# A change to a kernel

A Trainium2 kernel in raw Bass. Each change is traced through the code before it is run; then its result is given, and at the end why.

## The inputs

From the reference program:

~~~python
kernel_name = 'mk_xattn_ffn_d1_seqx_r8_8c0a59'
~~~

The reference program's inputs, by name, type and shape:

~~~text
x: float32 [32, 64, 128]
ctx_1024: float32 [32, 64, 128]
L0_xattn_Wq: float32 [128, 128]
L0_ffn_gate_W: float32 [128, 8]
L0_ffn_W1: float32 [8, 128, 256]
L0_ffn_b1: float32 [8, 256]
L0_ffn_W2: float32 [8, 256, 128]
L0_ffn_b2: float32 [8, 128]
~~~

## The kernel

This version passes the check below. Lines that stand in the diff are not repeated here, as marked.

~~~python
import concourse.bass as bass
from concourse import mybir
from contextlib import ExitStack
fp32 = mybir.dt.float32
fp16 = mybir.dt.float16
i32 = mybir.dt.int32
ALU = mybir.AluOpType
ACT = mybir.ActivationFunctionType
AX = mybir.AxisListType
class Chain:
    def __init__(self, engine, semaphore, base=0):
        self.engine, self.semaphore, self.base, self.count = engine, semaphore, base, 0
    def mark(self, instruction):
        instruction.then_inc(self.semaphore, 1)
        self.count += 1
    def wait(self):
        self.engine.wait_ge(self.semaphore, self.base + self.count)
    def link(self, instruction):
        self.mark(instruction)
        self.wait()
def xattn_moe(nc, x, ctx, wq, gate_w, w1, b1, w2, b2, out):
    P = 128
    BATCH, SEQ, D = x.shape
    E, _, HID = w1.shape
    TOKENS = BATCH * SEQ
    TILES = TOKENS // P
    TG = 4
    GROUPS = TILES // TG
    GT = TG * P
    C = HID // P
    EPS = 1e-5
# ... lines 32 to 44 stand in the diff
            return stack.enter_context(nc.sbuf_tensor(name, shape, dt))
        def bank(name):
            return stack.enter_context(nc.psum_tensor(name, [P, 512], fp32))
        def sem(name):
            return stack.enter_context(nc.semaphore(name))
        x_sb = sb("x_sb", [P, TILES, D])
        ctx_sb = sb("ctx_sb", [P, TG, D])
        wq_sb = sb("wq_sb", [P, D])
        gate_sb = sb("gate_sb", [P, E])
        b1_rows = sb("b1_rows", [E * C, P])
        b2_rows = sb("b2_rows", [NB2, D])
        w1_sb = sb("w1_sb", [P, E, HID])
        w2_sb = sb("w2_sb", [P, E, C, D])
        ident = sb("ident", [P, P])
        ident16 = sb("ident16", [P, P], fp16)
        mask = sb("mask", [P, P])
        restart = sb("restart", [P, TG, E])
# ... lines 62 to 68 stand in the diff
        w2_lo = sb("w2_lo", [P, E, C, D], fp16)
        gate_hi = sb("gate_hi", [P, E], fp16)
        gate_lo = sb("gate_lo", [P, E], fp16)
        b2_cat = sb("b2_cat", [NB2, D], fp16)
        stats = sb("stats", [P, TILES, 6])
        mv = sb("mv", [P, TILES, 2])
        rstd = sb("rstd", [P, TILES])
        xn = sb("xn", [P, TG, D])
        xnT = sb("xnT", [P, TG, P])
        ctxT = sb("ctxT", [P, TG, P])
        gT = sb("gT", [P, TG, P])
        neg_s = sb("neg_s", [P, TG, P])
        neg_max = sb("neg_max", [P, TG])
        probs = sb("probs", [P, TG, P])
        row_sum = sb("row_sum", [P, TG])
        inv_sum = sb("inv_sum", [P, TG])
        probsT = sb("probsT", [P, TG, P])
        uT = sb("uT", [P, TG, P])
        x1 = sb("x1", [P, TG, D])
        stats2 = sb("stats2", [P, TG, 6])
        mv2 = sb("mv2", [P, TG, 2])
        var2 = sb("var2", [P, TG])
        rstd2 = sb("rstd2", [P, TG])
        xf = sb("xf", [P, TG, D])
        logits = sb("logits", [P, TG, E])
        top8 = sb("top8", [P, TG, 8])
        below = sb("below", [P, TG, E])
        gate_exp = sb("gate_exp", [P, TG, E])
        is_second = sb("is_second", [P, TG, E])
        nth = sb("nth", [P, TG, E])
        one_above = sb("one_above", [P, TG])
        above = sb("above", [P, TG, E])
        chosen = sb("chosen", [P, TG, E])
        sum_two = sb("sum_two", [P, TG])
        sum_all = sb("sum_all", [P, TG])
        inv_two = sb("inv_two", [P, TG])
        weight = sb("weight", [P, TG, E])
        weight_y = sb("weight_y", [P, TG, E])
        weight_cat = sb("weight_cat", [P, TG, NB2], fp16)
        weight_catT = sb("weight_catT", [NB2, TG, P], fp16)
# ... lines 109 to 128 stand in the diff
        probs_ready, probsT_ps, probsT_ready = sem("probs_ready"), sem("probsT_ps"), sem("probsT_ready")
        uT_ps, uT_ready, attn_ps = sem("uT_ps"), sem("uT_ready"), sem("attn_ps")
        x1_ready, var2_ready, rstd2_ready = sem("x1_ready"), sem("var2_ready"), sem("rstd2_ready")
        xf_ready, xfT_ps, xhi_ready, xlo_ready = sem("xf_ready"), sem("xfT_ps"), sem("xhi_ready"), sem("xlo_ready")
        base_ready = sem("base_ready")
# ... lines 134 to 140 stand in the diff
        def tiles(t):
            return t[:, :].rearrange("p (t n) -> p t n", n=P)
        def over(ap, n):
# ... lines 144 to 169 stand in the diff
                next_context(g + 2)
                store(g)
            store(GROUPS - 2)
            store(GROUPS - 1)
# ... lines 174 to 190 stand in the diff
            def score_product(a):
                pe.wait_ge(gT_ready, a + 1)
                pe.wait_ge(ctxT_ready, a + 1)
                for t in range(TG):
# ... lines 195 to 202 stand in the diff
                    last = nc.tensor.matmul(tiles(psC)[:, t, :], ctx_sb[:, t, :], probsT[:, t, :],
                                            start=True, stop=True)
                last.then_inc(uT_ps, 1)
            def value_product(a, first):
                pe.wait_ge(uT_ready, a + 1)
                if not first:
                    pe.wait_ge(b2_added, a)
                for t in range(TG):
# ... lines 211 to 218 stand in the diff
                    o = psB[:, t * E:(t + 1) * E]
                    hi, lo = (v[:, a, t * P:(t + 1) * P] for v in (x_hi, x_lo))
                    nc.tensor.matmul(o, hi, gate_hi[:, :], start=True, stop=False)
                    nc.tensor.matmul(o, hi, gate_lo[:, :], start=False, stop=False)
                    last = nc.tensor.matmul(o, lo, gate_hi[:, :], start=False, stop=True)
                last.then_inc(logits_ps, 1)
            cat_ps = psD[0:NB2, 0:TG * P // 2].bitcast(fp16).rearrange("p (t n) -> p t n", n=P)
            def cat_transposes(g):
                pe.wait_ge(cat_ready, g + 1)
                for t in range(TG):
                    last = nc.tensor.transpose(cat_ps[:, t, :], weight_cat[:, t, :], ident16[:, :])
                last.then_inc(catT_ps, 1)
            def b2_product(g):
                pe.wait_ge(catT_ready, g + 1)
                for t in range(TG):
                    last = nc.tensor.matmul(tiles(psD)[:, t, :], weight_catT[:, t, :], b2_cat[:, :],
                                            start=True, stop=True)
                last.then_inc(b2_ps, 1)
            def hidden_product(g, e, first=False):
                u = (g * E + e) * C
                if e == 0:
                    pe.wait_ge(xlo_ready, g + 1)
                for c in range(C):
                    if not first:
                        pe.wait_ge(h_ready, u + c - 1)
                    w = slice(c * P, (c + 1) * P)
                    nc.tensor.matmul(psH[c][:, :], w1_hi[:, e, w], x_hi[:, g, :], start=True, stop=False)
                    nc.tensor.matmul(psH[c][:, :], w1_hi[:, e, w], x_lo[:, g, :], start=False, stop=False)
                    nc.tensor.matmul(psH[c][:, :], w1_lo[:, e, w], x_hi[:, g, :], start=False,
                                     stop=True).then_inc(z_ps, 1)
# ... lines 249 to 270 stand in the diff
                for e in range(E):
                    if e < E - 1:
                        hidden_product(g, e + 1)
                    elif attention:
                        hidden_product(g + 1, 0)
# ... lines 276 to 302 stand in the diff
        @block.scalar
        def _(act):
            def copy(dst, src, ready, scale=1.0):
                nc.scalar.activation(dst, src, ACT.Copy, scale=scale).then_inc(ready, 1)
            def transposed(a):
                act.wait_ge(xnT_ps, a + 1)
                copy(xnT[:, :, :], tiles(psA), xnT_ready)
                act.wait_ge(ctxT_ps, a + 1)
                copy(ctxT[:, :, :], tiles(psB), ctxT_ready)
            def gram_out(a):
# ... lines 313 to 323 stand in the diff
            def context_out(a):
                act.wait_ge(uT_ps, a + 1)
                copy(uT[:, :, :], tiles(psC), uT_ready)
            def x_hi_part(a):
                act.wait_ge(xfT_ps, a + 1)
                copy(x_hi[:, a, :], psA[:, :], xhi_ready, scale=SX)
            def gate_exps(a):
                act.wait_ge(below_ready, a + 1)
                nc.scalar.activation(gate_exp[:, :, :], below[:, :, :], ACT.Exp).then_inc(gate_exp_ready, 1)
            cat_ps = psD[0:NB2, 0:TG * P // 2].bitcast(fp16).rearrange("p (t n) -> p t n", n=P)
            def cat_out(g):
# ... lines 335 to 354 stand in the diff
                    elif attention:
# ... lines 356 to 383 stand in the diff
        @block.gpsimd
        def _(pool):
            nc.gpsimd.memset(ident[:, :], 0.0).then_inc(const_zero, 1)
            nc.gpsimd.memset(ident16[:, :], 0.0).then_inc(const_zero, 1)
            nc.gpsimd.memset(mask[:, :], 0.0).then_inc(const_zero, 1)
            pool.wait_ge(const_zero, 3)
            nc.gpsimd.affine_select(out=ident[:, :], in_=ident[:, :], compare_op=ALU.not_equal, fill=1.0, base=0,
                                    pattern=[[-1, P]], channel_multiplier=1).then_inc(const_ready, 1)
            nc.gpsimd.affine_select(out=ident16[:, :], in_=ident16[:, :], compare_op=ALU.not_equal, fill=1.0,
                                    base=0, pattern=[[-1, P]], channel_multiplier=1).then_inc(const_zero, 1)
            nc.gpsimd.affine_select(out=mask[:, :], in_=mask[:, :], compare_op=ALU.is_ge, fill=MASKED, base=0,
                                    pattern=[[-1, P]], channel_multiplier=1).then_inc(const_zero, 1)
            pool.wait_ge(const_zero, 5)
            nc.gpsimd.memset(mask[SEQ:P, 0:SEQ], MASKED).then_inc(const_zero, 1)
            pool.wait_ge(const_zero, 6)
            nc.gpsimd.memset(restart[:, :, :], 1.0).then_inc(const_zero, 1)
            pool.wait_ge(const_zero, 7)
            nc.gpsimd.memset(restart[:, :, 0:1], 0.0)
            nc.gpsimd.memset(half[:, :], -0.5).then_inc(const_ready, 1)
            nc.gpsimd.memset(weight_cat[:, :, :], 0.0).then_inc(const_ready, 1)
            nc.gpsimd.memset(b2_cat[:, :], 0.0).then_inc(const_ready, 1)
            pool.wait_ge(const_ready, 4)
            def inv_std(dst, var, n, ready):
                nc.gpsimd.tensor_tensor(dst, var, half[:, 0:n], ALU.pow).then_inc(ready, 1)
            def attention_rstd(a):
# ... lines 409 to 447 stand in the diff
                for t in range(t0, t1):
                    last = nc.vector.bn_stats(stats[:, t, :], x_sb[:, t, :])
                chain.link(last)
                for t in range(t0, t1):
                    last = nc.vector.bn_aggr(mv[:, t, :], stats[:, t, :])
                chain.link(last)
                nc.vector.tensor_scalar(mv[:, t0:t1, 1], mv[:, t0:t1, 1], EPS, None, ALU.add).then_inc(var_ready, 1)
# ... lines 455 to 472 stand in the diff
                    last = nc.vector.scalar_tensor_tensor(
                        out=x1[:, t, :], in0=tiles(psD)[:, t, :], scalar=inv_sum[:, t:t + 1],
                        in1=x_sb[:, a * TG + t, :], op0=ALU.mult, op1=ALU.add)
                chain.link(last)
                for t in range(TG):
                    last = nc.vector.bn_stats(stats2[:, t, :], x1[:, t, :])
                chain.link(last)
                for t in range(TG):
                    last = nc.vector.bn_aggr(mv2[:, t, :], stats2[:, t, :])
                chain.link(last)
                nc.vector.tensor_scalar(var2[:, :], mv2[:, :, 1], EPS, None, ALU.add).then_inc(var2_ready, 1)
# ... lines 484 to 506 stand in the diff
                chain.link(nc.vector.tensor_tensor_scan(
                    nth[:, :, :].rearrange("p t e -> p (t e)"), restart[:, :, :].rearrange("p t e -> p (t e)"),
                    is_second[:, :, :].rearrange("p t e -> p (t e)"), 0.0, ALU.mult, ALU.add))
                chain.link(TT(nth[:, :, :], nth[:, :, :], over(one_above[:, :], E), ALU.add))
# ... lines 511 to 516 stand in the diff
                chain.link(nc.vector.reduce_sum(sum_all[:, :], gate_exp[:, :, :], axis=AX.X))
                chain.link(nc.vector.scalar_tensor_tensor(out=sum_two[:, :], in0=sum_all[:, :], scalar=1e-8,
# ... lines 519 to 525 stand in the diff
                nc.vector.scalar_tensor_tensor(out=weight_cat[:, :, 32:32 + E], in0=weight[:, :, :], scalar=SX,
                                               in1=weight_cat[:, :, 0:E], op0=ALU.mult,
# ... lines 528 to 546 stand in the diff
                                                          scalar=weight_y[:, t, e:e + 1], in1=o,
                                                          op0=ALU.mult, op1=ALU.add)
# ... lines 549 to 555 stand in the diff
                dve.wait_ge(b2_added, g + 1)
            LINKS = 3 + 14
            def group(g, attention, chain):
# ... lines 559 to 569 stand in the diff
                    elif attention:
                        hidden_lo(g + 1, 0)
# ... lines 572 to 579 stand in the diff
            dve.wait_ge(rstd_ready, 1)
            first_norm(0)
            dve.wait_ge(small_in, 16 * 5)
            dve.wait_ge(const_ready, 4)
            nc.vector.tensor_scalar(gate_hi[:, :], gate_sb[:, :], SW, None, ALU.mult)
            rows = [slice(32 * q, 32 * q + E) for q in range(3)]
            for r in rows:
                last = nc.vector.tensor_scalar(b2_cat[r, :], b2_rows[r, :], SW, None, ALU.mult)
            last.then_inc(small_hi, 1)
            dve.wait_ge(small_hi, 1)
            nc.vector.scalar_tensor_tensor(out=gate_lo[:, :], in0=gate_sb[:, :], scalar=SW, in1=gate_hi[:, :],
                                           op0=ALU.mult, op1=ALU.subtract)
# ... lines 592 to 618 stand in the diff
                group(g, True, inner)
                assert inner.count == LINKS, inner.count
            group(GROUPS - 1, False, Chain(dve, dve_chain, LINKS_BEFORE + (GROUPS - 1) * LINKS))
_INS = ['x', 'ctx_1024', 'L0_xattn_Wq', 'L0_ffn_gate_W', 'L0_ffn_W1', 'L0_ffn_b1', 'L0_ffn_W2', 'L0_ffn_b2']
_OUTS = [((32, 64, 128), 'float32')]
def kernel(**inputs):
    import numpy as _np
    import concourse.bacc as _bacc
    from concourse import mybir as _mybir
    from concourse.bass_utils import run_bass_kernel_spmd as _run
    nc = _bacc.Bacc("TRN2", target_bir_lowering=False, num_devices=1)
    arrays, args = {}, []
    for name in _INS:
        a = _np.ascontiguousarray(inputs[name])
        arrays[f"in_{name}_dram"] = a
        args.append(nc.dram_tensor(f"in_{name}_dram", a.shape, _mybir.dt.from_np(a.dtype), kind="ExternalInput").ap())
    for i, (shape, dtype) in enumerate(_OUTS):
        dt = _mybir.dt.from_np(_np.dtype(dtype))
        args.append(nc.dram_tensor(f"out_{i}_dram", shape, dt, kind="ExternalOutput").ap())
    xattn_moe(nc, *args)
    r = _run(nc, [arrays], core_ids=[0])
    return r.results[0]["out_0_dram"]
~~~

## The check

Each version is built for the chip and then run in the instruction-level simulator with its race detector on. The run must end, and the outputs must be finite and agree with the reference within bounds. A version can fail by a data race, a semaphore race, a deadlock, NaN or inf, wrong values, a read of memory that it has not written, or a refusal by the build. The simulator fills memory that was never written with NaN and refuses most reads of bytes that still belong to an earlier tile.

## Change 1, to the kernel above

~~~diff
--- before.py
+++ after.py
@@ -32,13 +32,19 @@
     SCALE = float(D) ** -0.5
     MASKED = 1e30
     SX, SW, SH = 16.0, 64.0, 16.0
-    HB = 4
-    LO_CREDIT, Y_CREDIT, YF_CREDIT = HB, 1, 2
+    HB = 2 * C
+    Y_FREE = 2
+    SPLIT = [e % 2 == 0 for e in range(E)]
+    NSPLIT = sum(SPLIT)
+    PAIRS = E // 2
     NB2 = 3 * 32
     x_v = x.rearrange("b s d -> (b s) d").rearrange("(t p) d -> p t d", p=P)
     ctx_v = ctx.rearrange("b s d -> (b s) d").rearrange("(t p) d -> p t d", p=P)
     out_v = out.rearrange("b s d -> (b s) d").rearrange("(t p) d -> p t d", p=P)
-    w2_v = w2.rearrange("e (c p) n -> e p c n", p=P)
+    w1_v = w1.rearrange("e d h -> d e h")
+    w2_v = w2.rearrange("e (c p) n -> p e c n", p=P)
+    def splits(g, e):
+        return g * NSPLIT + sum(SPLIT[0:e + 1])
     stack = ExitStack()
     with stack:
         def sb(name, shape, dt=fp32):
@@ -62,7 +68,7 @@
         half = sb("half", [P, TILES])
         gram = sb("gram", [P, D])
         wqT = sb("wqT", [P, D])
-        b1T = sb("b1T", [P, E * C])
+        b1T = sb("b1T", [P, 2, E * C])
         w1_hi = sb("w1_hi", [P, E, HID], fp16)
         w1_lo = sb("w1_lo", [P, E, HID], fp16)
         w2_hi = sb("w2_hi", [P, E, C, D], fp16)
@@ -109,20 +115,22 @@
         x_hi = sb("x_hi", [P, GROUPS, GT], fp16)
         x_lo = sb("x_lo", [P, GROUPS, GT], fp16)
         h = sb("h", [P, HB, GT])
-        h_hi = sb("h_hi", [P, HB, GT], fp16)
-        h_lo = sb("h_lo", [P, HB, GT], fp16)
+        h_hi = sb("h_hi", [P, C, GT], fp16)
+        h_lo = sb("h_lo", [P, C, GT], fp16)
         acc = sb("acc", [P, TILES, D])
         psA, psB, psC, psD = (bank(f"ps{c}") for c in "ABCD")
         psH = [bank(f"psH{i}") for i in range(2)]
         psY = [bank(f"psY{i}") for i in range(2)]
         wq_in, small_in = sem("wq_in"), sem("small_in")
         x_in, ctx_in = [sem("x_in0"), sem("x_in_rest")], sem("ctx_in")
-        w_in = [sem(f"w_in{e}") for e in range(E)]
+        w1_in = [sem(f"w1_in{p}") for p in range(PAIRS)]
+        w2_in = [sem(f"w2_in{p}") for p in range(PAIRS)]
         out_done = sem("out_done")
         const_zero, const_ready = sem("const_zero"), sem("const_ready")
         prep_ps, gram_ready, wqT_ready = sem("prep_ps"), sem("gram_ready"), sem("wqT_ready")
         b1_ready, small_hi, small_lo = sem("b1_ready"), sem("small_hi"), sem("small_lo")
-        whi_ready, wlo_ready = sem("whi_ready"), sem("wlo_ready")
+        w1hi_ready, w1lo_ready = sem("w1hi_ready"), sem("w1lo_ready")
+        w2hi_ready, w2lo_ready = sem("w2hi_ready"), sem("w2lo_ready")
         var_ready, rstd_ready, xn_ready = sem("var_ready"), sem("rstd_ready"), sem("xn_ready")
         xnT_ps, xnT_ready, ctxT_ps, ctxT_ready = sem("xnT_ps"), sem("xnT_ready"), sem("ctxT_ps"), sem("ctxT_ready")
         gT_ps, gT_ready, scores_ps, neg_ready = sem("gT_ps"), sem("gT_ready"), sem("scores_ps"), sem("neg_ready")
@@ -134,7 +142,7 @@
         logits_ps, below_ready, gate_exp_ready = sem("logits_ps"), sem("below_ready"), sem("gate_exp_ready")
         cat_ready, catT_ps, catT_ready, b2_ps, b2_added = (
             sem("cat_ready"), sem("catT_ps"), sem("catT_ready"), sem("b2_ps"), sem("b2_added"))
-        z_ps, h_ready, hhi_ready, hlo_ready = sem("z_ps"), sem("h_ready"), sem("hhi_ready"), sem("hlo_ready")
+        z_ps, h_ready, hlo_ready = sem("z_ps"), sem("h_ready"), sem("hlo_ready")
         y_ps, y_used = sem("y_ps"), sem("y_used")
         dve_chain = sem("dve_chain")
         block = stack.enter_context(nc.Block())
@@ -144,26 +152,23 @@
             return ap.unsqueeze(2).broadcast_to([P, TG, n])
         @block.sync
         def _(sp):
-            sp.dma_start(wq_sb[:, :], wq).then_inc(wq_in, 16)
             sp.dma_start(x_sb[:, 0:TG, :], x_v[:, 0:TG, :]).then_inc(x_in[0], 16)
             sp.dma_start(ctx_sb[:, :, :], ctx_v[:, 0:TG, :]).then_inc(ctx_in, 16)
-            sp.dma_start(gate_sb[:, :], gate_w).then_inc(small_in, 16)
-            sp.dma_start(b1_rows[:, :], b1.rearrange("e (c p) -> (e c) p", p=P)).then_inc(small_in, 16)
-            for q in range(3):
-                sp.dma_start(b2_rows[32 * q:32 * q + E, :], b2).then_inc(small_in, 16)
-            def weights(e):
-                sp.dma_start(w1_sb[:, e, :], w1[e, :, :]).then_inc(w_in[e], 16)
-                sp.dma_start(w2_sb[:, e, :, :], w2_v[e, :, :, :]).then_inc(w_in[e], 16)
-            for e in range(0, 4):
-                weights(e)
+            def weights(p):
+                e = slice(2 * p, 2 * p + 2)
+                sp.dma_start(w1_sb[:, e, :], w1_v[:, e, :]).then_inc(w1_in[p], 16)
+                for i in range(2 * p, 2 * p + 2):
+                    sp.dma_start(w2_sb[:, i, :, :], w2_v[:, i, :, :]).then_inc(w2_in[p], 16)
+            weights(0)
+            weights(1)
             sp.dma_start(x_sb[:, TG:, :], x_v[:, TG:, :]).then_inc(x_in[1], 16)
-            for e in range(4, E):
-                weights(e)
+            weights(2)
+            weights(3)
             def next_context(a):
                 sp.wait_ge(uT_ps, a)
                 sp.dma_start(ctx_sb[:, :, :], ctx_v[:, bass.ts(a, TG), :]).then_inc(ctx_in, 16)
             def store(g):
-                sp.wait_ge(y_used, YF_CREDIT + (g + 1) * E)
+                sp.wait_ge(y_used, Y_FREE + (g + 1) * E)
                 sp.dma_start(out_v[:, bass.ts(g, TG), :], acc[:, bass.ts(g, TG), :]).then_inc(out_done, 16)
             next_context(1)
             for g in range(0, GROUPS - 2):
@@ -174,17 +179,17 @@
             sp.wait_ge(out_done, 16 * GROUPS)
         @block.tensor
         def _(pe):
-            def transposes(bank_ap, src, ready):
-                for t in range(TG):
+            def transposes(bank_ap, src, ready, wait):
+                for t in range(TG):
+                    wait(t)
                     last = nc.tensor.transpose(bank_ap[:, t, :], src[:, t, :], ident[:, :])
                 last.then_inc(ready, 1)
             def xn_ctx_transposes(a, first=False):
-                pe.wait_ge(xn_ready, a + 1)
-                transposes(tiles(psA), xn, xnT_ps)
+                transposes(tiles(psA), xn, xnT_ps, lambda t: pe.wait_ge(xn_ready, a * TG + t + 1))
                 pe.wait_ge(ctx_in, 16 * (a + 1))
                 if not first:
                     pe.wait_ge(below_ready, a)
-                transposes(tiles(psB), ctx_sb, ctxT_ps)
+                transposes(tiles(psB), ctx_sb, ctxT_ps, lambda t: None)
             def gram_product(a):
                 pe.wait_ge(xnT_ready, a + 1)
                 nc.tensor.matmul(psC[:, :], gram[:, :], xnT[:, :, :], start=True, stop=True).then_inc(gT_ps, 1)
@@ -195,8 +200,7 @@
                     last = nc.tensor.matmul(tiles(psA)[:, t, :], gT[:, t, :], ctxT[:, t, :], start=True, stop=True)
                 last.then_inc(scores_ps, 1)
             def probs_transposes(a):
-                pe.wait_ge(probs_ready, a + 1)
-                transposes(tiles(psB), probs, probsT_ps)
+                transposes(tiles(psB), probs, probsT_ps, lambda t: pe.wait_ge(probs_ready, a * TG + t + 1))
             def context_product(a):
                 pe.wait_ge(probsT_ready, a + 1)
                 for t in range(TG):
@@ -211,8 +215,7 @@
                     last = nc.tensor.matmul(tiles(psD)[:, t, :], uT[:, t, :], wqT[:, :], start=True, stop=True)
                 last.then_inc(attn_ps, 1)
             def xf_transposes(a):
-                pe.wait_ge(xf_ready, a + 1)
-                transposes(tiles(psA), xf, xfT_ps)
+                transposes(tiles(psA), xf, xfT_ps, lambda t: pe.wait_ge(xf_ready, a * TG + t + 1))
             def logit_product(a):
                 pe.wait_ge(xlo_ready, a + 1)
                 for t in range(TG):
@@ -249,22 +252,29 @@
             def output_product(g, e):
                 n = g * E + e
                 i = e % 2
-                pe.wait_ge(hlo_ready, LO_CREDIT + (n + 1) * C)
+                if SPLIT[e]:
+                    pe.wait_ge(hlo_ready, splits(g, e))
+                else:
+                    pe.wait_ge(h_ready, (n + 1) * C)
                 pe.wait_ge(y_used, n + 1)
                 for t in range(TG):
+                    o = tiles(psY[i])[:, t, :]
+                    tok = slice(t * P, (t + 1) * P)
                     for c in range(C):
-                        hi = h_hi[:, C * i + c, t * P:(t + 1) * P]
-                        lo = h_lo[:, C * i + c, t * P:(t + 1) * P]
-                        o = tiles(psY[i])[:, t, :]
-                        nc.tensor.matmul(o, hi, w2_hi[:, e, c, :], start=(c == 0), stop=False)
-                        nc.tensor.matmul(o, hi, w2_lo[:, e, c, :], start=False, stop=False)
-                        last = nc.tensor.matmul(o, lo, w2_hi[:, e, c, :], start=False, stop=(c == C - 1))
+                        first, final = c == 0, c == C - 1
+                        if SPLIT[e]:
+                            nc.tensor.matmul(o, h_hi[:, c, tok], w2_hi[:, e, c, :], start=first, stop=False)
+                            nc.tensor.matmul(o, h_hi[:, c, tok], w2_lo[:, e, c, :], start=False, stop=False)
+                            last = nc.tensor.matmul(o, h_lo[:, c, tok], w2_hi[:, e, c, :], start=False, stop=final)
+                        else:
+                            last = nc.tensor.matmul(o, h[:, C * i + c, tok], w2_sb[:, e, c, :], start=first,
+                                                    stop=final)
                 last.then_inc(y_ps, 1)
             def group(g, attention):
                 a = g + 1
-                slots = {3: lambda: cat_transposes(g), 5: lambda: b2_product(g)}
+                slots = {1: lambda: cat_transposes(g), 5: lambda: b2_product(g)}
                 if attention:
-                    slots.update({1: lambda: xn_ctx_transposes(a), 2: lambda: gram_product(a),
+                    slots.update({2: lambda: xn_ctx_transposes(a), 3: lambda: gram_product(a),
                                   4: lambda: score_product(a), 6: lambda: probs_transposes(a),
                                   7: lambda: context_product(a), 9: lambda: value_product(a, False),
                                   12: lambda: xf_transposes(a), 14: lambda: logit_product(a)})
@@ -276,27 +286,29 @@
                     slots.get(2 * e, lambda: None)()
                     output_product(g, e)
                     slots.get(2 * e + 1, lambda: None)()
-            pe.sem_inc(y_ps, Y_CREDIT)
             pe.wait_ge(const_ready, 1)
             pe.wait_ge(wq_in, 16)
             nc.tensor.matmul(psC[:, 0:D], wq_sb[:, :], wq_sb[:, :], start=True, stop=True)
             nc.tensor.transpose(psC[:, D:2 * D], wq_sb[:, :], ident[:, :]).then_inc(prep_ps, 1)
+            pe.wait_ge(small_in, 16 * 5)
+            nc.tensor.transpose(psD[:, 0:E * C], b1_rows[:, :], ident[0:E * C, 0:E * C]).then_inc(prep_ps, 1)
             xn_ctx_transposes(0, first=True)
             pe.wait_ge(wqT_ready, 1)
             gram_product(0)
-            pe.wait_ge(small_in, 16 * 5)
-            nc.tensor.transpose(psD[:, 0:E * C], b1_rows[:, :], ident[0:E * C, 0:E * C]).then_inc(prep_ps, 1)
             score_product(0)
             probs_transposes(0)
             context_product(0)
             pe.wait_ge(b1_ready, 1)
             value_product(0, True)
             xf_transposes(0)
+            pe.wait_ge(w1lo_ready, 1)
+            hidden_product(0, 0, first=True)
             pe.wait_ge(small_lo, 1)
-            pe.wait_ge(wlo_ready, 1)
-            hidden_product(0, 0, first=True)
             logit_product(0)
-            pe.wait_ge(wlo_ready, E)
+            pe.wait_ge(w1lo_ready, PAIRS)
+            pe.wait_ge(w2lo_ready, NSPLIT)
+            for p in range(PAIRS):
+                pe.wait_ge(w2_in[p], 32)
             for g in range(0, GROUPS - 1):
                 group(g, True)
             group(GROUPS - 1, False)
@@ -313,11 +325,10 @@
                 act.wait_ge(gT_ps, a + 1)
                 copy(gT[:, :, :], tiles(psC), gT_ready)
             def softmax(a):
-                act.wait_ge(neg_ready, a + 1)
-                for t in range(TG):
-                    last = nc.scalar.activation(probs[:, t, :], neg_s[:, t, :], ACT.Exp, bias=neg_max[:, t:t + 1],
-                                                scale=-1.0, accum_out=row_sum[:, t:t + 1])
-                last.then_inc(probs_ready, 1)
+                for t in range(TG):
+                    act.wait_ge(neg_ready, a * TG + t + 1)
+                    nc.scalar.activation(probs[:, t, :], neg_s[:, t, :], ACT.Exp, bias=neg_max[:, t:t + 1],
+                                         scale=-1.0, accum_out=row_sum[:, t:t + 1]).then_inc(probs_ready, 1)
             def probs_out(a):
                 act.wait_ge(probsT_ps, a + 1)
                 copy(probsT[:, :, :], tiles(psB), probsT_ready)
@@ -335,20 +346,22 @@
                 act.wait_ge(catT_ps, g + 1)
                 copy(weight_catT[:, :, :], cat_ps, catT_ready)
             def hidden_relu(g, e):
-                u = (g * E + e) * C
-                i = e % 2
+                n = g * E + e
                 for c in range(C):
-                    act.wait_ge(z_ps, u + c + 1)
-                    act.wait_ge(hlo_ready, u + c + 1)
-                    nc.scalar.activation(h[:, C * i + c, :], psH[c][:, :], ACT.Relu,
-                                         bias=b1T[:, e * C + c:e * C + c + 1],
-                                         scale=SH / (SX * SW)).then_inc(h_ready, 1)
+                    act.wait_ge(z_ps, n * C + c + 1)
+                    scale = SH / (SX * SW) if SPLIT[e] else 1.0
+                    bias = b1T[:, int(SPLIT[e]), e * C + c:e * C + c + 1]
+                    if SPLIT[e]:
+                        nc.scalar.activation(h_hi[:, c, :], psH[c][:, :], ACT.Relu, bias=bias, scale=scale)
+                    nc.scalar.activation(h[:, C * (e % 2) + c, :], psH[c][:, :], ACT.Relu, bias=bias,
+                                         scale=scale).then_inc(h_ready, 1)
             def group(g, attention):
                 a = g + 1
-                slots = {0: lambda: gate_exps(g), 3: lambda: cat_out(g)}
+                slots = {1: lambda: cat_out(g)}
                 if attention:
-                    slots.update({1: lambda: transposed(a), 2: lambda: gram_out(a), 5: lambda: softmax(a),
-                                  6: lambda: probs_out(a), 7: lambda: context_out(a), 12: lambda: x_hi_part(a)})
+                    slots.update({2: lambda: transposed(a), 3: lambda: gram_out(a), 5: lambda: softmax(a),
+                                  6: lambda: probs_out(a), 7: lambda: context_out(a), 12: lambda: x_hi_part(a),
+                                  15: lambda: gate_exps(a)})
                 for e in range(E):
                     if e < E - 1:
                         hidden_relu(g, e + 1)
@@ -356,28 +369,40 @@
                         hidden_relu(g + 1, 0)
                     slots.get(2 * e, lambda: None)()
                     slots.get(2 * e + 1, lambda: None)()
+            act.dma_start(wq_sb[:, :], wq).then_inc(wq_in, 16)
+            act.dma_start(gate_sb[:, :], gate_w).then_inc(small_in, 16)
+            act.dma_start(b1_rows[:, :], b1.rearrange("e (c p) -> (e c) p", p=P)).then_inc(small_in, 16)
+            for q in range(3):
+                act.dma_start(b2_rows[32 * q:32 * q + E, :], b2).then_inc(small_in, 16)
+            def w1_hi_part(p):
+                act.wait_ge(w1_in[p], 16)
+                copy(w1_hi[:, 2 * p:2 * p + 2, :], w1_sb[:, 2 * p:2 * p + 2, :], w1hi_ready, scale=SW)
+            def w2_hi_part(e):
+                act.wait_ge(w2_in[e // 2], 32)
+                copy(w2_hi[:, e, :, :], w2_sb[:, e, :, :], w2hi_ready, scale=SW)
             act.wait_ge(prep_ps, 1)
             copy(gram[:, :], psC[:, 0:D], gram_ready, scale=-SCALE)
             copy(wqT[:, :], psC[:, D:2 * D], wqT_ready)
+            act.wait_ge(prep_ps, 2)
+            nc.scalar.activation(b1T[:, 0, :], psD[:, 0:E * C], ACT.Copy, scale=SX * SW)
+            copy(b1T[:, 1, :], psD[:, 0:E * C], b1_ready, scale=SH)
+            act.wait_ge(b1_ready, 1)
             transposed(0)
             gram_out(0)
-            act.wait_ge(prep_ps, 2)
-            copy(b1T[:, :], psD[:, 0:E * C], b1_ready, scale=SH)
-            act.wait_ge(b1_ready, 1)
-            def weight_hi(e):
-                act.wait_ge(w_in[e], 32)
-                nc.scalar.activation(w1_hi[:, e, :], w1_sb[:, e, :], ACT.Copy, scale=SW)
-                copy(w2_hi[:, e, :, :], w2_sb[:, e, :, :], whi_ready, scale=SW)
-            weight_hi(0)
+            w1_hi_part(0)
+            w2_hi_part(0)
+            w1_hi_part(1)
             softmax(0)
-            weight_hi(1)
             probs_out(0)
-            weight_hi(2)
+            w2_hi_part(2)
             context_out(0)
-            for e in range(3, E):
-                weight_hi(e)
+            w1_hi_part(2)
+            w2_hi_part(4)
+            w1_hi_part(3)
+            w2_hi_part(6)
             x_hi_part(0)
             hidden_relu(0, 0)
+            gate_exps(0)
             for g in range(0, GROUPS - 1):
                 group(g, True)
             group(GROUPS - 1, False)
@@ -409,39 +434,18 @@
                 pool.wait_ge(var2_ready, a + 1)
                 inv_std(rstd2[:, :], var2[:, :], TG, rstd2_ready)
             def base_sum(a):
-                pool.wait_ge(xf_ready, a + 1)
+                pool.wait_ge(xf_ready, (a + 1) * TG)
                 nc.gpsimd.tensor_tensor(acc[:, bass.ts(a, TG), :], x1[:, :, :], xf[:, :, :],
                                         ALU.add).then_inc(base_ready, 1)
-            def hidden_hi(g, e):
-                n = g * E + e
-                i = e % 2
-                for c in range(C):
-                    pool.wait_ge(h_ready, n * C + c + 1)
-                    if c == 0:
-                        pool.wait_ge(y_ps, n)
-                    nc.gpsimd.tensor_copy(h_hi[:, C * i + c, :], h[:, C * i + c, :]).then_inc(hhi_ready, 1)
-            def group(g, attention):
-                for e in range(E):
-                    if e < E - 1:
-                        hidden_hi(g, e + 1)
-                    elif attention:
-                        hidden_hi(g + 1, 0)
-                    if e == 5 and attention:
-                        attention_rstd(g + 1)
-                        base_sum(g + 1)
             pool.wait_ge(var_ready, 1)
             inv_std(rstd[:, 0:TG], mv[:, 0:TG, 1], TG, rstd_ready)
             attention_rstd(0)
             base_sum(0)
             pool.wait_ge(var_ready, 2)
             inv_std(rstd[:, TG:], mv[:, TG:, 1], TILES - TG, rstd_ready)
-            nc.gpsimd.wait_ge(h_ready, 1)
-            nc.gpsimd.tensor_copy(h_hi[:, 0, :], h[:, 0, :]).then_inc(hhi_ready, 1)
-            nc.gpsimd.wait_ge(h_ready, 2)
-            nc.gpsimd.tensor_copy(h_hi[:, 1, :], h[:, 1, :]).then_inc(hhi_ready, 1)
             for g in range(0, GROUPS - 1):
-                group(g, True)
-            group(GROUPS - 1, False)
+                attention_rstd(g + 1)
+                base_sum(g + 1)
         @block.vector
         def _(dve):
             def first_norm_stats(t0, t1, chain):
@@ -455,18 +459,16 @@
             def first_norm(g):
                 for t in range(TG):
                     i = g * TG + t
-                    last = nc.vector.tensor_scalar(xn[:, t, :], x_sb[:, i, :], mv[:, i, 0:1], rstd[:, bass.ds(i, 1)],
-                                                   ALU.subtract, ALU.mult)
-                last.then_inc(xn_ready, 1)
+                    nc.vector.tensor_scalar(xn[:, t, :], x_sb[:, i, :], mv[:, i, 0:1], rstd[:, bass.ds(i, 1)],
+                                            ALU.subtract, ALU.mult).then_inc(xn_ready, 1)
             def mask_and_max(a, chain):
                 dve.wait_ge(scores_ps, a + 1)
                 for t in range(TG):
-                    last = nc.vector.tensor_tensor_reduce(
+                    nc.vector.tensor_tensor_reduce(
                         out=neg_s[:, t, :], in0=tiles(psA)[:, t, :], in1=mask[:, :], scale=1.0, scalar=3e38,
-                        op0=ALU.add, op1=ALU.min, accum_out=neg_max[:, t:t + 1])
-                last.then_inc(neg_ready, 1)
+                        op0=ALU.add, op1=ALU.min, accum_out=neg_max[:, t:t + 1]).then_inc(neg_ready, 1)
             def residual_and_norm(a, chain):
-                dve.wait_ge(probs_ready, a + 1)
+                dve.wait_ge(probs_ready, (a + 1) * TG)
                 chain.link(nc.vector.reciprocal(inv_sum[:, :], row_sum[:, :]))
                 dve.wait_ge(attn_ps, a + 1)
                 for t in range(TG):
@@ -484,23 +486,23 @@
             def second_norm(a):
                 dve.wait_ge(rstd2_ready, a + 1)
                 for t in range(TG):
-                    last = nc.vector.tensor_scalar(xf[:, t, :], x1[:, t, :], mv2[:, t, 0:1], rstd2[:, t:t + 1],
-                                                   ALU.subtract, ALU.mult)
-                last.then_inc(xf_ready, 1)
+                    nc.vector.tensor_scalar(xf[:, t, :], x1[:, t, :], mv2[:, t, 0:1], rstd2[:, t:t + 1],
+                                            ALU.subtract, ALU.mult).then_inc(xf_ready, 1)
             def x_lo_part(a):
                 dve.wait_ge(xhi_ready, a + 1)
                 nc.vector.scalar_tensor_tensor(out=x_lo[:, a, :], in0=psA[:, :], scalar=SX, in1=x_hi[:, a, :],
                                                op0=ALU.mult, op1=ALU.subtract).then_inc(xlo_ready, 1)
-            def gate(a, chain):
-                TT = nc.vector.tensor_tensor
+            first, second = top8[:, :, 0], top8[:, :, 1]
+            TT = nc.vector.tensor_tensor
+            def gate_top(a, chain):
                 dve.wait_ge(logits_ps, a + 1)
                 chain.link(nc.vector.tensor_scalar(logits[:, :, :], psB[:, 0:TG * E].rearrange("p (t e) -> p t e", e=E),
                                                    1.0 / (SX * SW), None, ALU.mult))
                 for t in range(TG):
                     last = nc.vector.max(top8[:, t, :], logits[:, t, :])
                 chain.link(last)
-                first, second = top8[:, :, 0], top8[:, :, 1]
                 TT(below[:, :, :], logits[:, :, :], over(first, E), ALU.subtract).then_inc(below_ready, 1)
+            def gate_choice(a, chain):
                 TT(is_second[:, :, :], logits[:, :, :], over(second, E), ALU.is_equal)
                 TT(one_above[:, :], first, second, ALU.is_gt)
                 chain.link(TT(above[:, :, :], logits[:, :, :], over(second, E), ALU.is_gt))
@@ -511,6 +513,7 @@
                 chain.link(nc.vector.scalar_tensor_tensor(out=chosen[:, :, :], in0=nth[:, :, :], scalar=2.0,
                                                           in1=is_second[:, :, :], op0=ALU.is_le, op1=ALU.mult))
                 chain.link(TT(chosen[:, :, :], chosen[:, :, :], above[:, :, :], ALU.add))
+            def gate_weights(a, chain):
                 dve.wait_ge(gate_exp_ready, a + 1)
                 chain.link(TT(chosen[:, :, :], chosen[:, :, :], gate_exp[:, :, :], ALU.mult))
                 nc.vector.reduce_sum(sum_two[:, :], chosen[:, :, :], axis=AX.X)
@@ -519,7 +522,7 @@
                                                           in1=sum_two[:, :], op0=ALU.mult, op1=ALU.add))
                 chain.link(nc.vector.reciprocal(inv_two[:, :], sum_two[:, :]))
                 chain.link(TT(weight[:, :, :], chosen[:, :, :], over(inv_two[:, :], E), ALU.mult))
-                dve.wait_ge(y_used, YF_CREDIT + a * E)
+                dve.wait_ge(y_used, Y_FREE + a * E)
                 nc.vector.tensor_scalar(weight_y[:, :, :], weight[:, :, :], 1.0 / (SH * SW), None, ALU.mult)
                 nc.vector.tensor_scalar(weight_cat[:, :, 64:64 + E], weight[:, :, :], SX, None, ALU.mult)
                 chain.link(nc.vector.tensor_scalar(weight_cat[:, :, 0:E], weight[:, :, :], SX, None, ALU.mult))
@@ -528,19 +531,17 @@
                                                op1=ALU.subtract).then_inc(cat_ready, 1)
                 dve.wait_ge(cat_ready, a + 1)
             def hidden_lo(g, e):
-                n = g * E + e
-                i = e % 2
-                for c in range(C):
-                    dve.wait_ge(hhi_ready, n * C + c + 1)
-                    nc.vector.tensor_tensor(h_lo[:, C * i + c, :], h[:, C * i + c, :], h_hi[:, C * i + c, :],
+                if SPLIT[e]:
+                    dve.wait_ge(h_ready, (g * E + e + 1) * C)
+                    nc.vector.tensor_tensor(h_lo[:, :, :], h[:, C * (e % 2):C * (e % 2 + 1), :], h_hi[:, :, :],
                                             ALU.subtract).then_inc(hlo_ready, 1)
             def add_expert(g, e, last_expert=False):
                 n = g * E + e
-                dve.wait_ge(y_ps, Y_CREDIT + n + 1)
+                dve.wait_ge(y_ps, n + 1)
                 if e == 0:
                     dve.wait_ge(base_ready, g + 1)
                 else:
-                    dve.wait_ge(y_used, YF_CREDIT + n)
+                    dve.wait_ge(y_used, Y_FREE + n)
                 for t in range(TG):
                     o = acc[:, g * TG + t, :]
                     last = nc.vector.scalar_tensor_tensor(out=o, in0=tiles(psY[e % 2])[:, t, :],
@@ -549,7 +550,7 @@
                 last.then_inc(y_used, 1)
             def add_b2(g):
                 dve.wait_ge(b2_ps, g + 1)
-                dve.wait_ge(y_used, YF_CREDIT + g * E + 3)
+                dve.wait_ge(y_used, Y_FREE + g * E + 3)
                 o = acc[:, bass.ts(g, TG), :]
                 nc.vector.scalar_tensor_tensor(out=o, in0=tiles(psD), scalar=1.0 / (SX * SW), in1=o,
                                                op0=ALU.mult, op1=ALU.add).then_inc(b2_added, 1)
@@ -559,11 +560,11 @@
                 a = g + 1
                 slots = {5: lambda: add_b2(g)}
                 if attention:
-                    slots.update({-1: lambda: first_norm(a), 4: lambda: mask_and_max(a, chain),
+                    slots.update({2: lambda: first_norm(a), 4: lambda: mask_and_max(a, chain),
                                   9: lambda: residual_and_norm(a, chain), 11: lambda: second_norm(a),
-                                  13: lambda: x_lo_part(a)})
-                slots[0] = lambda: gate(g, chain)
-                slots.get(-1, lambda: None)()
+                                  13: lambda: x_lo_part(a), 15: lambda: gate_top(a, chain)})
+                slots[0] = lambda: gate_weights(g, chain)
+                gate_choice(g, chain)
                 for e in range(E):
                     if e < E - 1:
                         hidden_lo(g, e + 1)
@@ -572,8 +573,7 @@
                     slots.get(2 * e, lambda: None)()
                     add_expert(g, e)
                     slots.get(2 * e + 1, lambda: None)()
-            dve.sem_inc(hlo_ready, LO_CREDIT)
-            dve.sem_inc(y_used, YF_CREDIT)
+            dve.sem_inc(y_used, Y_FREE)
             chain = Chain(dve, dve_chain)
             dve.wait_ge(x_in[0], 16)
             first_norm_stats(0, TG, chain)
@@ -592,27 +592,32 @@
             nc.vector.scalar_tensor_tensor(out=b2_cat[rows[2], :], in0=b2_rows[rows[2], :], scalar=SW,
                                            in1=b2_cat[rows[2], :], op0=ALU.mult,
                                            op1=ALU.subtract).then_inc(small_lo, 1)
-            def weight_lo(e):
-                dve.wait_ge(whi_ready, e + 1)
-                nc.vector.scalar_tensor_tensor(out=w1_lo[:, e, :], in0=w1_sb[:, e, :], scalar=SW, in1=w1_hi[:, e, :],
-                                               op0=ALU.mult, op1=ALU.subtract)
+            def w1_lo_part(p):
+                dve.wait_ge(w1hi_ready, p + 1)
+                w = (slice(None), slice(2 * p, 2 * p + 2), slice(None))
+                nc.vector.scalar_tensor_tensor(out=w1_lo[w], in0=w1_sb[w], scalar=SW, in1=w1_hi[w],
+                                               op0=ALU.mult, op1=ALU.subtract).then_inc(w1lo_ready, 1)
+            def w2_lo_part(e):
+                dve.wait_ge(w2hi_ready, splits(0, e))
                 nc.vector.scalar_tensor_tensor(out=w2_lo[:, e, :, :], in0=w2_sb[:, e, :, :], scalar=SW,
                                                in1=w2_hi[:, e, :, :], op0=ALU.mult,
-                                               op1=ALU.subtract).then_inc(wlo_ready, 1)
+                                               op1=ALU.subtract).then_inc(w2lo_ready, 1)
             mask_and_max(0, chain)
-            weight_lo(0)
-            weight_lo(1)
+            w1_lo_part(0)
+            w2_lo_part(0)
+            w1_lo_part(1)
             residual_and_norm(0, chain)
             second_norm(0)
-            weight_lo(2)
+            w2_lo_part(2)
             x_lo_part(0)
-            weight_lo(3)
             dve.wait_ge(x_in[1], 16)
             first_norm_stats(TG, TILES, chain)
-            for e in range(4, E):
-                weight_lo(e)
-            dve.wait_ge(rstd_ready, 2)
+            w1_lo_part(2)
+            w2_lo_part(4)
             hidden_lo(0, 0)
+            gate_top(0, chain)
+            w1_lo_part(3)
+            w2_lo_part(6)
             LINKS_BEFORE = chain.count
             for g in range(0, GROUPS - 1):
                 inner = Chain(dve, dve_chain, LINKS_BEFORE + g * LINKS)
~~~

### Trace

1. Hunks, in order.
 - Constants: HB = 2*C, Y_FREE = 2, SPLIT true for even e, NSPLIT, PAIRS, w1_v, w2_v, splits().
 - Buffers: b1T becomes [P, 2, E*C]; h_hi and h_lo shrink to C slots.
 - Semaphores: w1_in/w2_in per pair; w1hi, w1lo, w2hi, w2lo; hhi_ready goes.
 - sync: weights by pair; small loads leave this queue.
 - tensor: per-tile waits on xn_ready, probs_ready, xf_ready; odd experts multiply fp32 h by w2_sb; slots move; b1 transpose and prologue move.
 - scalar: per-tile softmax; hidden_relu writes h_hi and h and loses its hlo_ready wait; small DMAs; weight parts.
 - gpsimd: hidden_hi and its loop go.
 - vector: per-tile increments; gate split into top, choice, weights; hidden_lo one op; first_norm moves from slot -1 to slot 2; `dve.wait_ge(rstd_ready, 2)` is deleted.

2. Sizes: out is (32, 64, 128), so TOKENS = 2048, TILES = 16, GROUPS = 4, GT = 512. The two psH banks and the old HB = 4 suggest C = 2; the old weight loops over four and the rest, with four weights() pairs now, suggest E = 8. h keeps 4 slots, h_hi and h_lo lose 2 KiB per partition each, and b1T gains 64 bytes. Space falls.

3. Weights. Each w2_in[p] receives two DMAs of 16, and readers ask for 32, the full count, which is the only value the Trainium skill's DMA page lets stand for landed data. w1_in[p] gets 16 and is waited at 16. w2hi_ready counts e = 0, 2, 4, 6 as 1, 2, 3, 4, and `splits(0, e)` gives 1, 2, 3, 4. The tensor queue waits w1lo_ready 4, w2lo_ready 4 and every w2_in at 32 before the groups, so odd experts' raw w2_sb has landed.

4. Does hidden_relu overwrite a slot still in use, now that its hlo_ready wait is gone? Take n = 2: it writes h_hi[0..1] and h[0..1], whose readers are hidden_lo(0) and output_product(0). It waits z_ps >= 5, raised by hidden_product(0,2), issued in iteration e = 1, after output_product(0,0). Matmuls start and complete in program order by the skill's TensorE page, so output_product(0) is finished, and that had waited `hlo_ready, splits(0, 0)` = 1, so hidden_lo(0) is finished as well. For n = 3, h[2..3] was read by output_product(1), issued before hidden_product(0,3). At the border n = 8, hidden_product(1,0) follows output_product(0,6). h_lo is rewritten only after h_ready for the same n, hence behind the same chain. The order stands at all three places.

5. Scales. psH holds 1024·z. Even: 1/64 gives 16z with bias 16·b1, times 64·w2, giving 1024y. Odd: scale 1.0 with bias 1024·b1, times w2, also 1024y. weight_y divides by SH*SW = 1024 for both. b1T[:, 0] has no increment, but the following ScalarE copy into b1T[:, 1] raises b1_ready, and that queue is FIFO.

6. Accumulation in psY: for each t, the start=True matmul opens the group and all c finish before the next t opens one. No two groups overlap, so clearing the bank's bits harms nothing. Bank reuse: output_product(n) waits y_used >= n+1, that is 2 + (n-1), which is add_expert(n-2). Closed.

7. Per-tile counts. xn_ready, xf_ready, probs_ready and neg_ready rise four per group; waits use a*TG + t + 1, and whole-group readers use (a+1)*TG. psA for group 1's transposes: x_lo_part(0) precedes first_norm(1) on the vector queue, so xn_ready 5 covers it. psB: the context transposes wait below_ready >= a, raised by gate_top(a-1).

8. dve_chain. A full group now has gate_choice 5, gate_weights 6, gate_top 2, residual_and_norm 4: 17 = LINKS. gate_top(0) is counted in LINKS_BEFORE, which is set after it. The last group uses 11 and no base follows. The counts agree.

9. Deadlock in the prologue: w1_hi_part(0), w2_hi_part(0) and w1_hi_part(1) come before softmax(0), and the vector queue wants just those before residual_and_norm(0). logit_product(0) precedes the tensor wait for w1lo_ready 4, so gate_top(0) can run, then w1_lo_part(3). gate_exps(0) comes after hidden_relu(0,0), and its consumer gate_weights(0) comes in group 0. No cycle appears.

10. The deleted wait. `dve.wait_ge(rstd_ready, 2)` stood before the groups. Its writer remains on gpsimd: `pool.wait_ge(var_ready, 2)` then `inv_std(rstd[:, TG:], mv[:, TG:, 1], TILES - TG, rstd_ready)`, writing columns 4..15 and raising rstd_ready to 2. The reader is first_norm(1), slot 2 of group 0, with `rstd[:, bass.ds(i, 1)]` for i = 4..7. The printed first_norm has no wait of its own. The only remaining vector wait on this semaphore is `dve.wait_ge(rstd_ready, 1)` before first_norm(0), which covers columns 0..3.

11. Does another path order that read? Vector waits from first_norm_stats(TG, ...) to first_norm(1) are: w1hi_ready, w2hi_ready, h_ready, logits_ps, gate_exp_ready, y_used, cat_ready, y_ps, base_ready >= 1. The Pool-raised one is base_ready, from base_sum(0), which is issued before the second inv_std; reaching 1 says nothing about a later instruction. Through the tensor and scalar queues: their printed waits in that stretch lead to DMAs, each other and the vector queue; neither waits on rstd_ready, and removal of hhi_ready cuts the old Pool traffic too. rstd2_ready 2 would cover it, being later on Pool, but it is awaited in second_norm(1), slot 11, after the read. Nothing orders write and read.

12. Group 2 and group 3: first_norm(2) comes after second_norm(1), whose rstd2_ready 2 follows the inv_std in Pool order, so only columns 4..7 are exposed. In time, the small Pool operation probably runs long before group 0 slot 2, so the values would likely be right; the fault is lack of order.

13. Weighing: buffers, scales, counts and queue cycles all close. The single fault is the unordered read of rstd columns 4..7 by VectorE against the Pool write, present on every schedule as a missing edge. A read of memory not yet written would need the Pool to be very late, so the race detector is expected to report a data race on rstd first.

Verdict before the run: it fails with a data race (chance of passing: 6 in 100).

### Result

The version failed with a data race.

~~~text
RaceCondition: Single-core race (core 0)
READ(rstd) without proper synchronization with prior op WRITE(rstd) which is Pool instruction #21, but this READ is only synchronized with Pool instructions through #20.
Prior Instruction I-1539 :  PL TensorTensor wait:S[var_ready]>=2 out=[dt.float32@rstd_set+4:[[16, 128], [1, 12]]] in=[dt.float32@mv_set+9:[[32, 128], [2, 12]], dt.float32@half_set:[[16, 128], [1, 12]]] op=AluOpType.pow  update:S[rstd_ready]++1
Current Instruction I-1707 : DVE TensorScalarPtr out=[dt.float32@xn_set:[[512, 128], [1, 128]]] in=[dt.float32@x_sb_set+512:[[2048, 128], [1, 128]], dt.float32@mv_set+8:[[32, 128], [1, 1]], dt.float32@rstd_set+4:[[16, 128], [1, 1]]] op0=AluOpType.subtract reverse0=False op1=AluOpType.mult reverse1=False apply_transpose=False is_tensor_scalar_addr=False is_scalar_tensor_tensor=False is_tensor_tensor_scan=False negate_second_output=False  update:S[xn_ready]++1
~~~

## Trying a fix

Steps 10 and 11 found this fault. DVE I-1707 is `first_norm(1)` reading rstd+4; PL I-1539, Pool #21, is the second `inv_std`, awaited nowhere. The cover through #20 fits the `base_ready` path. The deleted rstd_ready wait must return before the groups.

~~~diff
--- before.py
+++ after.py
@@ -619,4 +619,5 @@
             w1_lo_part(3)
             w2_lo_part(6)
+            dve.wait_ge(rstd_ready, 2)
             LINKS_BEFORE = chain.count
             for g in range(0, GROUPS - 1):
~~~

The wait at 2 orders Pool #21 before every later `first_norm`, covering columns 4..15 at once. Pool reaches it after `xf_ready` 4 and `var_ready` 2, both raised earlier on the vector queue, so no cycle forms. No link is added, so LINKS and LINKS_BEFORE keep their values. The remaining risk is a second race hidden behind this first stop, in the moved slots or in left-out lines; the recounted bank and buffer reuses show none. Chance of passing: 90 in 100.

The patched version passed the check.

The pass confirms that the restored edge cures the race; it was not run on a chip. "awaited nowhere" is too wide: no wait asks `rstd_ready` for 2, but `second_norm(1)` awaits `rstd2_ready` 2, later on Pool, after the read. The Vector instructions between the new wait and the read, among them `gate_choice(0, inner)` and `add_expert(0, 0)`, now wait for Pool #21 too, although they do not read `rstd`. Just before `first_norm(a)` in slot 2 is another place, not run.

## Why change 1 failed

By the Trainium skill's architecture overview, engines run independently and synchronise only through semaphores; one engine's read of another engine's compute write needs a signal that covers the write, directly or through another engine, as one from the write itself or from a later compute instruction or explicit drain on its queue does. Before the change, the wait ahead of `hidden_lo(0, 0)` gave the reader that signal. A chip has no edge here either, so a late Pool would let `xn` be computed from columns not yet written.

The trace in hindsight. Steps 10 and 11 decided it, and both hold on the race. Recounted: 5 + 6 + 2 + 4 = 17 links, 11 in the last group; `z_ps` 5 for n = 2; `xn_ready` 5 for a = 1; `b1T` gains 64 bytes. Step 11's list of Vector waits omits those on `dve_chain`, which Vector itself raises, so the finding stands. Step 2 inferred C = 2 and E = 8 from nearby lines. The patched version's pass, with one wait added, settles for the simulator the doubts closed in steps 3 to 9.

To carry over. When a change deletes a wait on a compute write and moves its reader, list the signals the reading engine has seen from the writing engine, directly or through a third engine, and check that one of them covers the write, as one from the write itself or from a compute instruction or explicit drain after it on that engine's queue does.
